# A change to a kernel

A Trainium2 kernel in raw Bass. Each change is traced through the code before it is run; then its result is given, and at the end why.

## The inputs

From the reference program:

~~~python
kernel_name = 'mk_conv_attn_hybrid_d4_conv_nchw128_r4_6cc230'
~~~

The reference program's inputs, by name, type and shape:

~~~text
x: float32 [32, 32, 16, 16]
L0_conv_g: float32 [32]
L0_conv_w_qkv: float32 [384, 32]
L0_conv_mem_kv: float32 [2, 4, 32, 4]
L0_conv_w_out: float32 [32, 128]
L0_conv_b_out: float32 [32]
L1_conv_weight_comp: float32 [32, 169]
L1_conv_kpe: float32 [1, 1, 51, 51]
L2_attn_v_matrix: float32 [4, 8, 1, 32, 32]
L2_attn_q_matrix: float32 [4, 8, 1, 32, 32]
L2_ffn_router_w: float32 [32, 8]
L2_ffn_router_b: float32 [8]
L2_ffn_expert_w: float32 [8, 32, 32]
L2_ffn_expert_b: float32 [8, 32]
L3_attn_Wq: float32 [32, 32]
L3_attn_bq: float32 [32]
L3_attn_Wk: float32 [32, 32]
L3_attn_bk: float32 [32]
L3_attn_Wv: float32 [32, 32]
L3_attn_bv: float32 [32]
L3_attn_Wu: float32 [32, 64]
L3_attn_bu: float32 [64]
L3_attn_pos_w: float32 [1023]
L3_attn_ln_gamma: float32 [64]
L3_attn_ln_beta: float32 [64]
L3_attn_Wf: float32 [64, 32]
L3_attn_bf: float32 [32]
L3_ffn_ffn_w1: float32 [33, 19, 32, 128]
L3_ffn_ffn_b1: float32 [33, 19, 128]
L3_ffn_ffn_w2: float32 [33, 19, 128, 32]
L3_ffn_ffn_b2: float32 [33, 19, 32]
L3_ffn_wq: float32 [33, 19, 32, 32]
L3_ffn_wk: float32 [33, 19, 32, 32]
L3_ffn_wv: float32 [33, 19, 32, 32]
L3_ffn_wo: float32 [33, 19, 32, 32]
L3_ffn_attn_mask: bool [33, 19]
L3_ffn_ffn_mask: bool [33, 19]
~~~

## The kernel

This version passes the check below. Parts that the changes do not touch are left out, as marked.

~~~python
import concourse.bass as bass
import numpy as np
from concourse import mybir
from contextlib import ExitStack
F32 = mybir.dt.float32
BF16 = mybir.dt.bfloat16
I32 = mybir.dt.int32
ALU = mybir.AluOpType
ACT = mybir.ActivationFunctionType
AXX = mybir.AxisListType.X
B, C, H, W = 32, 32, 16, 16
N = H * W
J, G = 4, 8
S = N // 128
COLS = G * N
CH = 512
NCH = COLS // CH
QN = 4
NQ = N // QN
HEADS, DH = 4, 32
MEM = 4
KS, CONV_P = 51, 13
R = H - 1
CLASSES = 9
CLASS0 = 2
CLASS_SPANS = [(-15, -8), (-7, -4), (-3, -2), (-1, -1), (0, 0), (1, 1), (2, 3), (4, 7), (8, 15)]
LAYERS, ZHEADS = 4, 8
# ... lines 28 to 34 stand in the diff
class Mem:
    pass
def gather_squares(pe, m, bank, sq, g, first, final):
    for q in range(QN):
        mm = pe.matmul(m.ps[32 * q:32 * q + 32, bank, 0:NQ], m.gather[:, g, :],
                       sq[:, g * N + q * NQ:g * N + (q + 1) * NQ], start=first, stop=final)
    return mm
SPREAD_SETS = ((0, 0, G // 2), (4, G // 2, G))
BANKS_FREE = NCH // 2
def spread_rows(pe, m, spread):
    for bank, g0, g1 in SPREAD_SETS:
# ... lines 46 to 51 left out
def spread_chunk(m, k):
    bank, g0, g1 = SPREAD_SETS[k // BANKS_FREE]
    at = (2 * k - g0) * NQ
# ... lines 55 to 60 left out
def token_norm(m, sem, name, parts, outs, eps, mean_w, gamma=None, ready=None):
# ... lines 62 to 71 left out
    ps = m.ps
# ... lines 73 to 104 left out
    def run_act(act):
# ... lines 106 to 110 left out
        act.activation(m.rstd[:, NQ:2 * NQ], ps[:, NCH, 0:NQ], ACT.Sqrt, bias=eps,
                       scale=1.0 / (C * n)).then_inc(std_ready, 1)
# ... lines 113 to 123 left out
def instance_norm(nc, m, sem, name, src, dst, src_loaded, beside_sp, first_act=None, beside_pool=None, then_act=None,
# ... lines 125 to 130 left out
    with nc.Block() as block:
        @block.vector
        def _(dve):
            for g in range(G):
                if src_loaded and g % 2 == 0:
                    dve.wait_ge(src_loaded[g // 2], 16)
                dve.bn_stats(m.bst[:, 6 * g:6 * g + 6], src[:, g * N:(g + 1) * N]).then_inc(stats, 1)
# ... lines 138 to 141 left out
            dve.reciprocal(m.inv8[:, :], m.std8[:, :]).then_inc(inv, 1)
            dve.wait_ge(inv, 1)
            for g in range(G):
                c = slice(g * N, (g + 1) * N)
                dve.tensor_scalar(dst[:, c], src[:, c], m.bag[:, 2 * g:2 * g + 1], m.inv8[:, g:g + 1],
                                  ALU.subtract, ALU.mult).then_inc(done, 1)
        @block.scalar
        def _(act):
# ... lines 150 to 152 left out
            act.activation(m.std8[:, :], m.bag[:, 1:2 * G:2], ACT.Sqrt, bias=m.eps[:, 0:1]).then_inc(std, 1)
# ... lines 154 to 162 left out
        if beside_pe:
            @block.tensor
            def _(pe):
# ... lines 166 to 191 stand in the diff
    qsum_ready = sem("la_qsum_ready")
    qinv_ready = sem("la_qinv_ready")
# ... lines 194 to 232 stand in the diff
                    mm = gather_squares(pe, m, 4, m.tmpB, g, g == 0, g == G - 1)
            mm.then_inc(norm2_ready, 1)
            pe.wait_ge(inv_ready, 2)
# ... lines 236 to 324 stand in the diff
            dve.reciprocal(m.rstd[:, 0:NQ], m.rstd[:, NQ:2 * NQ]).then_inc(inv_ready, 1)
            for k in range(NCH):
                c = slice(k * CH, (k + 1) * CH)
# ... lines 328 to 384 stand in the diff
                dve.wait_ge(out_ready, k + 1)
                dve.scalar_tensor_tensor(m.x[:, c], ps[:, k, :], m.bout[:, 0:1], m.x[:, c],
                                         ALU.add, ALU.add).then_inc(added, 1)
        @block.scalar
        def _(act):
            for k in range(NCH):
                c = slice(k * CH, (k + 1) * CH)
# ... lines 392 to 432 stand in the diff
            sp.dma_start(m.scratch_w, m.wclass[:, :, :]).then_inc(m.classes_stored, 16)
            sp.wait_ge(m.classes_stored, 16)
            sp.wait_ge(qt_copied, UN)
            for half, dst in enumerate((m.bl, m.br)):
                for q in range(8):
                    src = bass.AP(tensor=m.scratch_w.tensor, offset=m.scratch_w.offset + (q + half) * (2 * R + 1),
                                  ap=[[1, W], [CLASSES * (2 * R + 1), C], [1, W]])
# ... lines 440 to 463 stand in the diff
    zt = m.tmpA
    T = m.big
# ... lines 466 to 470 left out
    turned = sem("cv_turned")
    turned_copied = sem("cv_turned_copied")
# ... lines 473 to 480 left out
    with nc.Block() as block:
        @block.sync
        def _(sp):
            sp.wait_ge(turned_copied, 1)
            last = d.pos_w.shape[0] - 1
# ... lines 486 to 498 left out
        def _(pe):
# ... lines 500 to 504 left out
            pe.matmul(ps[:, 4, :], m.exchange[:, :], m.kmat_rev[:, :, :].rearrange("p s n -> p (s n)"),
                      start=True, stop=True).then_inc(turned, 1)
# ... lines 507 to 519 left out
            pe.matmul(ps[:, 5, :], m.exchange[:, :], m.relt[:, :, :].rearrange("p s n -> p (s n)"),
                      start=True, stop=True).then_inc(turned, 1)
# ... lines 522 to 565 left out
def linear_transformer(nc, m, sem):
    ps = m.ps
# ... lines 568 to 591 left out
    def half(t, hf):
# ... lines 593 to 721 left out
    ps = m.ps
# ... lines 723 to 797 left out
            def step(ins):
                nonlocal n
                ins.then_inc(steps, 1)
                n += 1
                dve.wait_ge(steps, n)
# ... lines 803 to 859 left out
    ps = m.ps
# ... lines 861 to 868 left out
    v_ready = sem("sa_v_ready")
# ... lines 870 to 880 left out
    order = [(g, h, jp) for g in range(G) for h in range(AH) for jp in range(2)]
# ... lines 882 to 884 left out
    LAG = 6
    def rows_of(j):
        return slice(32 * j, 32 * j + 32)
# ... lines 888 to 1100 left out
def routed_blocks(nc, m, sem):
    ps = m.ps
# ... lines 1103 to 1120 left out
    def rows_of(j):
        return slice(32 * j, 32 * j + 32)
# ... lines 1123 to 1132 left out
    def in_turns(eng, regs, body, turns=2):
# ... lines 1134 to 1145 left out
    with nc.Block() as block:
# ... lines 1147 to 1170 left out
        def _(pe):
            regs = registers(pe, "pe")
            def body(p):
# ... lines 1174 to 1233 left out
                def project(k, bank):
                    pe.wait_ge(old["z2_copied"], k + 1)
                    pe.matmul(ps[:, bank, :], m.sabd[:, :], h[:, k * CH:(k + 1) * CH],
                              start=True, stop=True).then_inc(sg["u_ready"], 1)
# ... lines 1238 to 1287 left out
                def feed_forward():
                    pe.wait_ge(sg["up_loaded"], 16)
                    def up(w):
                        k, j = divmod(w, J)
                        rows = slice(32 * j, 32 * j + 32)
# ... lines 1293 to 1337 left out
        def _(act):
            regs = registers(act, "act")
            def body(p):
                sg = sets[p]
                def attention():
# ... lines 1343 to 1345 left out
                    def copy_values(k, bank):
                        act.wait_ge(sg["vt_ready"], k + 1)
                        act.activation(vtok[:, k * CH:(k + 1) * CH], ps[:, bank, :], ACT.Copy).then_inc(sg["vt_copied"], 1)
# ... lines 1349 to 1364 left out
                def down(k):
                    act.wait_ge(sg["z2_ready"], k + 1)
                    act.activation(h[:, k * CH:(k + 1) * CH], ps[:, 7 - k % 2, :], ACT.Identity,
                                   bias=m.b2[:, p:p + 1]).then_inc(sg["z2_copied"], 1)
# ... lines 1369 to 1395 left out
        def _(pool):
# ... lines 1397 to 1399 left out
            def body(p):
                sg, old = sets[p], sets[1 - p]
                def split(g):
                    mx = m.mx[:, g, :].rearrange("p (j s) -> p s j", s=S)
                    part = [m.parts[:, g % 2, :, :, 3 * g + i] for i in range(3)]
# ... lines 1405 to 1407 left out
                    pool.tensor_copy(part[0], mx).then_inc(sg["parts"], 1)
                    pool.wait_ge(sg["parts"], 4 * g + 1)
                    pool.tensor_tensor(m.left[:, :, :], mx, part[0], ALU.subtract).then_inc(sg["parts"], 1)
                    pool.wait_ge(sg["parts"], 4 * g + 2)
                    pool.tensor_copy(part[1], m.left[:, :, :]).then_inc(sg["parts"], 1)
                    pool.wait_ge(sg["parts"], 4 * g + 3)
                    pool.tensor_tensor(part[2], m.left[:, :, :], part[1], ALU.subtract).then_inc(sg["parts"], 1)
                def normalise(g):
                    pool.wait_ge(sg["inv_done"], g + 1)
                    pool.tensor_tensor(h[:, g * N:(g + 1) * N], m.yz[:, g, 0:N], m.yz[:, g, N:2 * N],
                                       ALU.mult).then_inc(sg["y_done"], 1)
# ... lines 1419 to 1437 left out
        def _(dve):
            regs = registers(dve, "dve")
            def choose(p, again=True):
                n = 0
                def step(ins):
                    nonlocal n
                    ins.then_inc(ctl, 1)
                    n += 1
                    dve.wait_ge(ctl, n)
# ... lines 1447 to 1456 left out
                st = m.state[:, 4 * p:4 * p + 3]
# ... lines 1458 to 1534 left out
    with nc.Block() as block:
        @block.vector
        def _(dve):
            for k in range(NCH):
                c = slice(k * CH, (k + 1) * CH)
                dve.tensor_tensor(m.x[:, c], m.x[:, c], h[:, c], ALU.add).then_inc(added, 1)
# ... lines 1541 to 1548 left out
def place(nc, m, ctx):
    def sb(name, shape, dt=F32):
        return ctx.enter_context(nc.sbuf_tensor(name, shape, dt))
    m.ps = ctx.enter_context(nc.psum_tensor("ps", [128, 8, CH], F32))
    R_ = sb("R", [128, 4 * B * N])
    P_ = sb("P", [128, 2 * COLS])
    Q_ = sb("Q", [128, 2 * COLS])
    m.x = sb("x", [128, COLS])
    m.z = sb("z", [128, COLS])
    m.tmpA = sb("tmpA", [128, COLS])
    m.tmpB, m.rstd = Q_[:, 0:COLS], Q_[:, COLS:2 * COLS]
    def view(at, names, dims, dt=F32, base=R_):
        size = 1
        for d in dims:
            size *= d
        t = base[:, at:at + (size // 2 if dt == BF16 else size)]
        if dt != F32:
            t = t.bitcast(dt)
        if len(dims) == 1:
            return t
        letters = "abcde"[:len(dims)]
        kw = {letters[i]: dims[i] for i in range(1, len(dims))}
# ... lines 1571 to 1579 stand in the diff
    m.qv = view(at, "", [LAYERS * ZHEADS * (128 + 32)])
    m.qbd = view(at, "", [LAYERS, ZHEADS, 128]); at += LAYERS * ZHEADS * 128
# ... lines 1582 to 1588 left out
    at = 3 * r + COLS + 1024
# ... lines 1590 to 1592 left out
    at = 0
# ... lines 1594 to 1611 left out
    m.atab = view(3 * r, "", [512])
    m.sel = view(3 * r, "", [G, 128], BF16)
    m.parts = view(3 * r + 1792, "", [2, S, J, 32], BF16)
    m.mrow = view(3 * r + 2048, "", [2, N], BF16)
    m.mx = view(3 * r + 2304, "", [G, J * S])
    m.left = view(3 * r + 2368, "", [S, J])
    m.z1 = view(2 * r - 8 * CH, "", [8, CH])
    def packed(t, dims_of):
        out, at = [], 0
        for dims in dims_of:
            out.append(view(at, "", dims, base=t))
            at += int(np.prod(dims))
# ... lines 1624 to 1631 stand in the diff
     m.bet, m.bu, m.bf, m.bqk, m.wqkbd, m.wvbd, m.rwbd, m.wubd, m.wfbd, revop, revstep, m.hcol) = packed(
        m.lasting, [[128], [128], [128], [AH, 32], [32], [E], [J], [E], [C], [C], [2], [2], [2], [1], [2],
# ... lines 1634 to 1637 left out
    m.identb = sb("identb", [128, 128], BF16)
    m.blkmean = sb("blkmean", [128, 128])
    m.blkmean64 = sb("blkmean64", [128, 128])
# ... lines 1641 to 1643 left out
    m.gs = sb("gs", [128, 1])
    m.small = sb("small", [128, 4])
    m.warm = sb("warm", [1, 1])
    m.bst = sb("bst", [128, 6 * G])
    m.bag = sb("bag", [128, 2 * G])
# ... lines 1649 to 1659 stand in the diff
    m.bl = view(3 * r, "", [C, W])
    m.br = view(3 * r + CH, "", [C, W])
    m.bparts = (view(0, "", [3, CH], BF16, base=P_), view(3 * r + 3200, "", [3, CH], BF16))
    m.onehot = (view(3 * r + 3200 + 768, "", [23 * W], BF16), view(3 * r + 3200 + 768 + 192, "", [23 * W], BF16))
# ... lines 1664 to 1668 left out
    at = COLS + 12 * N + 6 * CH + 2 * N
# ... lines 1670 to 1675 left out
    m.b1 = sb("b1", [128, 2])
    m.b2 = sb("b2", [128, 2])
    m.state = sb("state", [1, 8], I32)
    m.packed = sb("packed", [1, 1], I32)
# ... lines 1680 to 1687 left out
    m.base = view(2 * r + 5120, "", [NB + 1, NOPS])[0:1]
# ... lines 1689 to 1693 left out
def load_first(nc, m, sem, d):
    x_loaded = [sem(f"ld_x_loaded_{k}") for k in range(NCH)]
    set_up = sem("ld_set_up")
    def start_sp(sp):
        src = d.x.rearrange("(g j) c n -> (j c) g n", j=J)
        for k in range(NCH):
            sp.dma_start(m.x[:, k * CH:(k + 1) * CH].rearrange("p (g n) -> p g n", g=2),
                         src[:, 2 * k:2 * k + 2, :]).then_inc(x_loaded[k], 16)
        for s in range(S):
            for y in range(H // S):
                first = KS // 2 - R
                src = toeplitz_rows(d.kpe, (first + y + (S - 1 - s) * (H // S)) * KS + first, 1,
# ... lines 1706 to 1717 stand in the diff
        pool.memset(m.eps[:, 1:2], EPS_A).then_inc(set_up, 1)
        pool.memset(m.ones32[:, :], 1.0).then_inc(set_up, 1)
        pool.memset(m.lim[:, :], float(SPAN)).then_inc(set_up, 1)
    instance_norm(nc, m, sem, "gn0", m.x, m.z, x_loaded, start_sp, start_act, set_values)
def load_second(nc, m, sem, d):
    def start(sp):
        sp.dma_start(m.qv[:, :], d.qv).then_inc(m.loaded, 16)
        sp.dma_start(m.ew4[:, :, :], d.ew4).then_inc(m.loaded, 16)
        sp.dma_start(m.sele32[:, :, :], d.sele).then_inc(m.loaded, 16)
        sp.dma_start(m.masks[:, :, :], d.masks).then_inc(m.loaded, 16)
        sp.wait_ge(m.loaded_kpe, 16 * S * (H // S))
    cast = sem("l2_cast")
    left = sem("l2_left")
    rest = [t[:, :, :].rearrange("p c x -> p (c x)") for t in (m.bl, m.br)]
    def first_parts(act):
        for s, t in enumerate((m.ol, m.orr)):
            act.activation(m.onehot[s][:, :], t[:, :], ACT.Copy).then_inc(cast, 1)
        act.wait_ge(m.loaded_classes, 16 * 16)
        for s in range(2):
            act.activation(m.bparts[s][:, 0, :], rest[s], ACT.Copy).then_inc(cast, 1)
    def second_parts(act):
        for s in range(2):
            act.wait_ge(left, s + 1)
            act.activation(m.bparts[s][:, 1, :], rest[s], ACT.Copy).then_inc(cast, 1)
    def leave(pool):
        pool.wait_ge(m.loaded_classes, 16 * 16)
        for s in range(2):
            pool.wait_ge(cast, s + 3)
            pool.tensor_tensor(rest[s], rest[s], m.bparts[s][:, 0, :], ALU.subtract).then_inc(left, 1)
        for s in range(2):
            pool.wait_ge(cast, s + 5)
            pool.tensor_tensor(m.bparts[s][:, 2, :], rest[s], m.bparts[s][:, 1, :], ALU.subtract).then_inc(left, 1)
    instance_norm(nc, m, sem, "gn1", m.x, m.z, None, start, first_parts, leave, second_parts,
                  lambda pe: keep_busy(pe, m, 7, 8))
def prepare(dve, m, made):
    n = 0
    def step(ins):
        nonlocal n
# ... lines 1756 to 1763 stand in the diff
        step(dve.tensor_copy(m.ebpart[:, i, :], m.ebrep[:, :]))
        step(dve.tensor_tensor(m.ebrep[:, :], m.ebrep[:, :], m.ebpart[:, i, :], ALU.subtract))
        step(dve.tensor_tensor(m.ebbd[:, i, :].rearrange("p (j c) -> p j c", j=J),
                               m.ebpart[:, i, None, :].broadcast_to([128, J, C]),
# ... lines 1768 to 1778 left out
    base = m.base[:, :, :]
# ... lines 1780 to 1785 left out
def conv_attn_hybrid(nc, d):
    m = Mem()
    with ExitStack() as ctx:
        def stages(*runs, last=False):
            sems = []
            with ExitStack() as own:
                def sem(name):
                    sems.append(own.enter_context(nc.semaphore(name)))
                    return sems[-1]
# ... lines 1795 to 1815 left out
        m.scratch_w = nc.dram_tensor("scratch_w", [C, CLASSES, 2 * R + 1], F32, kind="Internal").ap()
# ... lines 1817 to 1820 left out
        m.loaded = ctx.enter_context(nc.semaphore("loaded"))
        m.loaded_classes = ctx.enter_context(nc.semaphore("loaded_classes"))
        m.classes_stored = ctx.enter_context(nc.semaphore("classes_stored"))
# ... lines 1824 to 1828 left out
def constants():
    import numpy as np
    p = np.arange(128)
    f = np.float32
# ... lines 1833 to 1839 stand in the diff
           "hcol": (p[:, None] % 32 // AHD == np.arange(AH)[None, :]).astype(f),
           "revop": (64 - np.arange(NOPS))[None, :].astype(f),
           "revstep": (64 - np.arange(NB + 1))[None, :].astype(f)}
    part, j, e = p // 32, p // E % J, p % E
# ... lines 1844 to 1849 left out
    own = (p[:, None] // C == b[None, :] % J)[:, None, :] & (b[None, None, :] // J == np.arange(G)[None, :, None])
# ... lines 1851 to 1858 left out
    for name, first, lo in (("ol", 0, -R), ("orr", 1, -R + 8)):
# ... lines 1860 to 1866 left out
def kernel(**inputs):
# ... lines 1868 to 1872 left out
    def tile(t):
        return np.tile(t, (J, 1))
# ... lines 1875 to 1879 left out
    def rows(t, n=128):
        return np.repeat(t.reshape(1, -1), n, axis=0)
    def below(t):
        return np.concatenate([t, np.zeros((128 - t.shape[0], t.shape[1]), t.dtype)])
    c = constants()
    eb, ew = a["L2_ffn_expert_b"], a["L2_ffn_expert_w"]
# ... lines 1886 to 1892 stand in the diff
               c["jmask"], rows(a["L2_ffn_router_b"]), np.tile(eb, (128 // E, 1)), rows(a["L3_attn_bv"]),
               tile(a["L3_attn_ln_gamma"].reshape(2, C).T), tile(a["L3_attn_ln_beta"].reshape(2, C).T),
               tile(a["L3_attn_bu"].reshape(2, C).T), tile(a["L3_attn_bf"].reshape(C, 1)),
# ... lines 1896 to 1929 left out
~~~

## The check

Each version is built for the chip and then run in the instruction-level simulator with its race detector on. The run must end, and the outputs must be finite and agree with the reference within bounds. A version can fail by a data race, a semaphore race, a deadlock, NaN or inf, wrong values, a read of memory that it has not written, or a refusal by the build. The simulator fills memory that was never written with NaN and refuses most reads of bytes that still belong to an earlier tile.

## Change 1, to the kernel above

~~~diff
--- before.py
+++ after.py
@@ -28,7 +28,7 @@
 E = 8
 AH, AHD = 4, 8
 NB, NOPS, HID = 33, 19, 128
-EARLY = 128 + 2 * 23 * W + 384 + C + MEM + 128 + B + 2 + CONV_P ** 2
+EARLY = 128 + 2 * 23 * W + 384 + C + MEM + 128 + MEM + 2 + CONV_P ** 2
 LASTING = 3 * 128 + AH * 32 + 32 + E + J + E + 2 * C + 9 + 7 * 128 + J * E + NOPS + NB + 1 + AH
 TOP, SPAN = 64, 8192
 EPS_GN, EPS_T, EPS_A = 1e-5, 1e-5, 1e-3
@@ -166,26 +166,40 @@
                 beside_pe(pe)
 def linear_attention(nc, m, sem):
     ps = m.ps
-    UN = G // 2 * J
-    LAG = 8
-    ek, ekt, vt, qt, qf = m.r0, m.r1, m.r2, m.r3, m.r0
-    xn = m.tmpA
+    UN = G * S
+    RND = 4
+    xn, ek, qt, qf = m.tmpA, m.ek, m.qtok, m.r0
     squared = sem("la_squared")
     norm2_ready = sem("la_norm2_ready")
     norm_ready = sem("la_norm_ready")
     inv_ready = sem("la_inv_ready")
     spread = sem("la_spread")
     w_scaled = sem("la_w_scaled")
+    wo_spread = sem("la_wo_spread")
+    wvo_ready = sem("la_wvo_ready")
+    wvo_made = sem("la_wvo_made")
     xn_ready = sem("la_xn_ready")
-    proj_ready = sem("la_proj_ready")
-    wvq_made = sem("la_wvq_made")
     classes = sem("la_classes")
+    ones_set = sem("la_ones_set")
+    memmax_ready = sem("la_memmax_ready")
+    memexp_done = sem("la_memexp_done")
+    mem_ready = sem("la_mem_ready")
+    mem_copied = sem("la_mem_copied")
+    w2mem_ready = sem("la_w2mem_ready")
+    w2mem_copied = sem("la_w2mem_copied")
+    kproj_ready = sem("la_kproj_ready")
     kmax_ready = sem("la_kmax_ready")
-    knegmax_ready = sem("la_knegmax_ready")
+    km_ready = sem("la_km_ready")
+    parts = sem("la_parts")
+    turned = sem("la_turned")
+    turned_copied = sem("la_turned_copied")
+    f_done = sem("la_f_done")
+    memterm = sem("la_memterm")
+    v_ready = sem("la_v_ready")
+    v_copied = sem("la_v_copied")
+    k_ready = sem("la_k_ready")
     kexp_done = sem("la_kexp_done")
-    kt_ready = sem("la_kt_ready")
-    kt_copied = sem("la_kt_copied")
-    v_copied = sem("la_v_copied")
+    q_ready = sem("la_q_ready")
     qmax_ready = sem("la_qmax_ready")
     qsub_done = sem("la_qsub_done")
     qexp_done = sem("la_qexp_done")
@@ -194,39 +208,32 @@
     qnorm_done = sem("la_qnorm_done")
     qt_ready = sem("la_qt_ready")
     qt_copied = sem("la_qt_copied")
-    memmax_ready = sem("la_memmax_ready")
-    memshift_done = sem("la_memshift_done")
-    memexp_done = sem("la_memexp_done")
-    memsum = sem("la_memsum")
-    memt_ready = sem("la_memt_ready")
-    memt_copied = sem("la_memt_copied")
-    memv_masked = sem("la_memv_masked")
-    ctx_ready = sem("la_ctx_ready")
-    ctx_copied = sem("la_ctx_copied")
     w2_ready = sem("la_w2_ready")
+    w2_summed = sem("la_w2_summed")
+    kinv_ready = sem("la_kinv_ready")
     w2_scaled = sem("la_w2_scaled")
     out_ready = sem("la_out_ready")
     added = sem("la_added")
-    order = [("k", u) for u in range(UN)] + [(p, u) for u in range(UN) for p in ("q", "v")]
-    def bank_free(eng, w):
-        if w >= 4:
-            p, u = order[w - 4]
-            if p == "k":
-                eng.wait_ge(kexp_done, 2 * (u + 1))
-            elif p == "v":
-                eng.wait_ge(v_copied, u + 1)
-            else:
-                eng.wait_ge(qsub_done, u + 1)
-    def unit(u):
-        return u % 4, 2 * (u // 4)
-    def tile(t, u):
-        g, s = divmod(u, S)
-        return t[:, :, :].rearrange("p (j g) n -> p j g n", j=J)[:, :, g, s * 128:(s + 1) * 128]
+    W2_BANKS = ((4, 0, 15), (5, 15, 30), (6, 30, 32))
+    def rows_of(j):
+        return slice(32 * j, 32 * j + 32)
+    def tokens(u):
+        return slice(u * 128, (u + 1) * 128)
     def by_head(t):
         return t.rearrange("p (j h) -> p j h", j=J)
+    def q_unit(u):
+        return qt[:, u, :, :].rearrange("p j (h d) -> p j h d", h=HEADS)
+    def q_bank(u):
+        i = u % RND
+        return ps[:, 0:4, i * 128:(i + 1) * 128].rearrange("p j (h d) -> p j h d", h=HEADS)
+    def q_stat(t, u):
+        return t[:, 16 * u:16 * u + 16]
     with nc.Block() as block:
         @block.tensor
         def _(pe):
+            pe.wait_ge(wo_spread, 1)
+            pe.matmul(ps[:, 7, 0:128], m.wvt[:, :], m.wobd[:, :], start=True, stop=True)
+            pe.matmul(ps[0:MEM, 7, 128:256], m.memvt[:, :], m.wobd[:, :], start=True, stop=True).then_inc(wvo_ready, 1)
             for k in range(NCH):
                 pe.wait_ge(squared, k + 1)
                 for g in (2 * k, 2 * k + 1):
@@ -236,89 +243,126 @@
             spread_rows(pe, m, spread)
             pe.wait_ge(w_scaled, 1)
             pe.wait_ge(xn_ready, NCH)
-            def project(w):
-                p, u = order[w]
-                j, g = unit(u)
-                rows = slice(32 * j, 32 * j + 32)
-                bank_free(pe, w)
-                if p == "k":
-                    mm = pe.matmul(ps[:, w % 4, :], m.wqkv[rows, 128:256], xn[rows, g * N:(g + 2) * N],
-                                   start=True, stop=True)
-                else:
-                    if w == UN:
-                        pe.wait_ge(wvq_made, 2)
-                    mm = pe.matmul(ps[:, w % 4, :], xn[:, u * 128:(u + 1) * 128], m.wvq[:, "vq".index(p), :],
-                                   start=True, stop=True)
-                mm.then_inc(proj_ready, 1)
-            def transposes(p, u):
-                j, g = unit(u)
-                if p == "k":
-                    if u >= 4:
-                        pe.wait_ge(kt_copied, u - 3)
-                    pe.wait_ge(kexp_done, 2 * (u + 1))
-                    src, ready = ek, kt_ready
-                else:
-                    if u < 4:
-                        pe.wait_ge(kt_copied, UN)
-                    else:
-                        pe.wait_ge(qt_copied, u - 3)
-                    pe.wait_ge(qnorm_done, u + 1)
-                    src, ready = qt, qt_ready
-                for q in range(4):
-                    b, s = (j * G + g + q // 2, q % 2) if p == "k" else (q * G + u // S, u % S)
-                    mm = pe.transpose(ps[:, 4 + u % 4, q * 128:(q + 1) * 128],
-                                      src[:, b, s * 128:(s + 1) * 128], m.ident[:, :])
-                mm.then_inc(ready, 1)
-            for w in range(3 * UN + LAG):
-                if w < 3 * UN:
-                    project(w)
-                if 4 <= w < UN + 4:
-                    transposes("k", w - 4)
-                if w == UN + 5:
-                    pe.wait_ge(memexp_done, 1)
-                    pe.wait_ge(kt_copied, UN)
-                    pe.transpose(ps[:, 4, 0:128], m.em[:, :], m.ident[:, :]).then_inc(memt_ready, 1)
-                if w == UN + 6:
-                    pe.wait_ge(memt_copied, 1)
-                if w >= UN + LAG and (w - UN - LAG) % 2 == 0:
-                    transposes("q", (w - UN - LAG) // 2)
-            pe.wait_ge(memv_masked, 1)
+            pe.wait_ge(wvo_made, 2)
+            def key_maxima(w):
+                j, g = w % J, 2 * (w // J)
+                if w >= J:
+                    pe.wait_ge(kmax_ready, w - J + 1)
+                pe.matmul(ps[:, j, :], m.wqkv[rows_of(j), 128:256], xn[rows_of(j), g * N:(g + 2) * N],
+                          start=True, stop=True).then_inc(kproj_ready, 1)
+            def value_round(r):
+                if r:
+                    pe.wait_ge(v_copied, RND * r)
+                for i in range(RND):
+                    for j in range(J):
+                        mm = pe.matmul(ps[:, 4 + j, i * 128:(i + 1) * 128], xn[rows_of(j), tokens(RND * r + i)],
+                                       m.wvo[rows_of(j), :], start=True, stop=True)
+                mm.then_inc(v_ready, 1)
+            def key_round(r):
+                if r:
+                    pe.wait_ge(kexp_done, 2 * r)
+                for i in range(RND):
+                    u = RND * r + i
+                    for j in range(J):
+                        o = ps[:, 4 + j, i * 128:(i + 1) * 128]
+                        pe.matmul(o, m.lsel[rows_of(j), u // S, :], m.kmrow[rows_of(j), :], start=True, stop=False)
+                    for j in range(J):
+                        o = ps[:, 4 + j, i * 128:(i + 1) * 128]
+                        mm = pe.matmul(o, xn[rows_of(j), tokens(u)], m.wqkv[rows_of(j), 128:256],
+                                       start=False, stop=True)
+                mm.then_inc(k_ready, 1)
+            def query_round(r):
+                if r:
+                    pe.wait_ge(qsub_done, RND * r)
+                for i in range(RND):
+                    for j in range(J):
+                        mm = pe.matmul(ps[:, j, i * 128:(i + 1) * 128], xn[rows_of(j), tokens(RND * r + i)],
+                                       m.wqkv[rows_of(j), 0:128], start=True, stop=True)
+                mm.then_inc(q_ready, 1)
+            def query_transposes(u):
+                pe.wait_ge(qnorm_done, u + 1)
+                if u:
+                    pe.wait_ge(qt_copied, u)
+                for j in range(J):
+                    mm = pe.transpose(ps[:, 7, j * 128:(j + 1) * 128], qt[:, u, j, :], m.ident[:, :])
+                mm.then_inc(qt_ready, 1)
+            def context(first, end):
+                for bank, b0, b1 in W2_BANKS:
+                    for b in range(max(first, b0), min(end, b1)):
+                        g, j = divmod(b, J)
+                        for s in range(S):
+                            u = S * g + s
+                            for h in range(HEADS):
+                                mm = pe.matmul(ps[rows_of(h), bank, (b - b0) * 33:(b - b0 + 1) * 33],
+                                               ek[:, u, j, rows_of(h)], m.vtok1[u][:, j, h, :],
+                                               start=(s == 0), stop=(s == S - 1))
+                        if b == b1 - 1:
+                            mm.then_inc(w2_ready, 1)
+            for r in range(NCH):
+                for i in range(J):
+                    key_maxima(J * r + i)
+                value_round(r)
+            pe.wait_ge(kmax_ready, UN)
+            query_round(0)
+            pe.wait_ge(parts, 4)
             pe.wait_ge(v_copied, UN)
+            pe.transpose(ps[:, 4, 0:64].bitcast(BF16), m.kparts[:, :, :].rearrange("p j r -> p (j r)"),
+                         m.identb[:, :]).then_inc(turned, 1)
+            pe.wait_ge(memexp_done, 1)
+            pe.transpose(ps[0:MEM, 5, 0:128], m.kem[:, :], m.ident[:, :]).then_inc(mem_ready, 1)
+            pe.wait_ge(mem_copied, 1)
+            for h in range(HEADS):
+                mm = pe.matmul(ps[rows_of(h), 6, 0:33], m.kemt[:, rows_of(h)], m.memvo[:, h, :],
+                               start=True, stop=True)
+            mm.then_inc(w2mem_ready, 1)
+            pe.wait_ge(turned_copied, 1)
+            pe.wait_ge(w2mem_copied, 1)
+            key_round(0)
+            key_round(1)
+            query_round(1)
+            key_round(2)
+            key_round(3)
+            pe.wait_ge(ones_set, 1)
+            pe.wait_ge(kexp_done, 2 * NCH)
+            for u in range(0, 4):
+                query_transposes(u)
+            query_round(2)
+            context(0, 8)
+            for u in range(4, 8):
+                query_transposes(u)
+            query_round(3)
+            context(8, 16)
+            for u in range(8, 12):
+                query_transposes(u)
+            context(16, 32)
+            for u in range(12, 16):
+                query_transposes(u)
             pe.wait_ge(qsub_done, UN)
-            pe.wait_ge(qt_copied, UN)
-            for q in range(B // 4 + 2):
-                if q < B // 4:
-                    if q >= 4:
-                        pe.wait_ge(ctx_copied, q - 3)
-                    for i in range(4):
-                        b = 4 * q + i
-                        o = ps[:, q % 4, i * 128:(i + 1) * 128]
-                        for s in range(S):
-                            pe.matmul(o, vt[:, b, s * 128:(s + 1) * 128], ekt[:, b, s * 128:(s + 1) * 128],
-                                      start=(s == 0), stop=False)
-                        mm = pe.matmul(o, m.memv_b[:, b, :], m.emt[:, :], start=False, stop=True)
-                    mm.then_inc(ctx_ready, 1)
-                if q >= 2:
-                    pe.wait_ge(ctx_copied, q - 1)
-                    for b in range(4 * (q - 2), 4 * (q - 1)):
-                        mm = pe.matmul(ps[:, 4 + b // 16, (b % 16) * 32:(b % 16) * 32 + 32], m.ct[:, b, :],
-                                       m.wo[:, :], start=True, stop=True)
-            mm.then_inc(w2_ready, 1)
             pe.wait_ge(w2_scaled, 1)
             for k in range(NCH):
+                pe.wait_ge(qt_copied, 4 * (k + 1))
                 for h in range(2):
                     for j in range(J):
-                        b = j * G + 2 * k + h
-                        mm = pe.matmul(ps[32 * j:32 * j + 32, k, h * N:(h + 1) * N], m.w2[:, b, :], qf[:, b, :],
-                                       start=True, stop=True)
+                        g = 2 * k + h
+                        mm = pe.matmul(ps[rows_of(j), k, h * N:(h + 1) * N], m.w2[:, g * J + j, :],
+                                       qf[:, j * G + g, :], start=True, stop=True)
                 mm.then_inc(out_ready, 1)
         @block.vector
         def _(dve):
             own = sem("la_dve")
-            dve.tensor_reduce(m.small[:, 0:1], m.memk[:, :], AXX, ALU.max).then_inc(memmax_ready, 1)
+            dve.tensor_tensor(m.wobd[:, :].rearrange("p (h c) -> p h c", h=HEADS),
+                              m.wo[:, None, :].broadcast_to([128, HEADS, C]),
+                              m.blkone[:, 0:128:C].unsqueeze(2).broadcast_to([128, HEADS, C]),
+                              ALU.mult).then_inc(wo_spread, 1)
+            dve.tensor_reduce(m.small[:, 0:1], m.memk[:, :], AXX, ALU.max).then_inc(own, 1)
             dve.tensor_scalar(m.gs[:, :], m.gcol[:, :], float(C) ** 0.5, None, ALU.mult).then_inc(own, 1)
-            dve.wait_ge(own, 1)
+            dve.wait_ge(own, 2)
+            dve.tensor_scalar(m.small[:, 1:2], m.small[:, 0:1], -1.0, None, ALU.mult).then_inc(memmax_ready, 1)
             dve.tensor_scalar(m.wqkv[:, :], m.wqkv[:, :], m.gs[:, 0:1], None, ALU.mult).then_inc(w_scaled, 1)
+            dve.wait_ge(wvo_ready, 1)
+            dve.tensor_scalar(m.wvo[:, :], ps[:, 7, 0:128], m.gs[:, 0:1], None, ALU.mult).then_inc(wvo_made, 1)
+            dve.tensor_copy(m.memvo[:, :, 0:C], ps[0:MEM, 7, 128:256].rearrange("p (h c) -> p h c", h=HEADS))\
+                .then_inc(wvo_made, 1)
             dve.wait_ge(norm_ready, 1)
             dve.tensor_scalar(m.rstd[:, NQ:2 * NQ], m.rstd[:, NQ:2 * NQ], 1e-12, None, ALU.max).then_inc(inv_ready, 1)
             dve.wait_ge(inv_ready, 1)
@@ -328,57 +372,49 @@
                 dve.wait_ge(spread, k // BANKS_FREE + 1)
                 dve.tensor_tensor(by_quarter(xn[:, c]), by_quarter(m.z[:, c]), spread_chunk(m, k),
                                   ALU.mult).then_inc(xn_ready, 1)
-            dve.wait_ge(memmax_ready, 1)
-            for u in range(UN):
-                j, g = unit(u)
+            for w in range(UN):
+                j, g = w % J, 2 * (w // J)
                 b = j * G + g
-                dve.wait_ge(proj_ready, u + 1)
+                dve.wait_ge(kproj_ready, w + 1)
                 dve.tensor_reduce(m.kmax[:, b:b + 2], ps[:, j, :].rearrange("p (a n) -> p a n", a=2),
                                   AXX, ALU.max).then_inc(kmax_ready, 1)
-                dve.wait_ge(kmax_ready, u + 1)
-                dve.tensor_scalar(m.knegmax[:, b:b + 2], m.kmax[:, b:b + 2], m.small[:, 0:1], -1.0,
-                                  ALU.max, ALU.mult).then_inc(knegmax_ready, 1)
-            dve.wait_ge(knegmax_ready, UN)
-            dve.tensor_tensor(m.em[:, :].rearrange("p (b m) -> p b m", m=MEM),
-                              m.memk[:, None, :].broadcast_to([128, B, MEM]),
-                              m.knegmax[:, :, None].broadcast_to([128, B, MEM]), ALU.add).then_inc(memshift_done, 1)
-            def normalise(u):
-                q = tile(qt, u).rearrange("p j (h d) -> p j h d", h=HEADS)
-                st = slice(16 * u, 16 * u + 16)
+            dve.wait_ge(kmax_ready, UN)
+            dve.tensor_scalar(m.kmax[:, :], m.kmax[:, :], m.small[:, 0:1], None, ALU.max).then_inc(km_ready, 1)
+            def subtract_maxima(u):
+                dve.tensor_reduce(by_head(q_stat(m.qmax, u)), q_bank(u), AXX, ALU.max).then_inc(qmax_ready, 1)
+                dve.wait_ge(qmax_ready, u + 1)
+                dve.tensor_tensor(q_unit(u), q_bank(u),
+                                  by_head(q_stat(m.qmax, u)).unsqueeze(3).broadcast_to([128, J, HEADS, DH]),
+                                  ALU.subtract).then_inc(qsub_done, 1)
+            def invert_sums(u):
                 dve.wait_ge(qexp_done, u + 1)
-                dve.tensor_reduce(by_head(m.qsum[:, st]), q, AXX, ALU.add).then_inc(qsum_ready, 1)
+                dve.tensor_reduce(by_head(q_stat(m.qsum, u)), q_unit(u), AXX, ALU.add).then_inc(qsum_ready, 1)
                 dve.wait_ge(qsum_ready, u + 1)
-                dve.reciprocal(m.qinv[:, st], m.qsum[:, st]).then_inc(qinv_ready, 1)
-            for u in range(UN):
-                p = ps[:, (UN + 2 * u) % 4, :].rearrange("p (j h d) -> p j h d", j=J, d=DH)
-                st = slice(16 * u, 16 * u + 16)
-                dve.wait_ge(proj_ready, UN + 2 * u + 1)
-                dve.tensor_reduce(by_head(m.qmax[:, st]), p, AXX, ALU.max).then_inc(qmax_ready, 1)
-                dve.wait_ge(qmax_ready, u + 1)
-                q = tile(qt, u).rearrange("p j (h d) -> p j h d", h=HEADS)
-                dve.tensor_tensor(q, p, by_head(m.qmax[:, st]).unsqueeze(3).broadcast_to([128, J, HEADS, DH]),
-                                  ALU.subtract).then_inc(qsub_done, 1)
-                if u >= 1:
-                    normalise(u - 1)
-            normalise(UN - 1)
-            dve.wait_ge(memexp_done, 1)
-            dve.tensor_reduce(m.memsum[:, :], m.em[:, :].rearrange("p (b m) -> p b m", m=MEM), AXX,
-                              ALU.add).then_inc(memsum, 1)
-            dve.wait_ge(memsum, 1)
-            dve.wait_ge(kexp_done, 2 * UN)
-            dve.tensor_tensor(m.ksum[:, :], m.ksum[:, :], m.memsum[:, :], ALU.add).then_inc(memsum, 1)
-            dve.wait_ge(memsum, 2)
-            dve.reciprocal(m.ksum[:, :], m.ksum[:, :]).then_inc(memsum, 1)
-            dve.wait_ge(memsum, 3)
-            dve.tensor_scalar(m.ksum[:, :], m.ksum[:, :], float(DH) ** -0.5, None, ALU.mult).then_inc(memsum, 1)
-            dve.wait_ge(m.classes_stored, 16)
-            for q in range(B // 4):
-                dve.wait_ge(ctx_ready, q + 1)
-                dve.tensor_tensor(m.ct[:, 4 * q:4 * q + 4, :], ps[:, q % 4, :].rearrange("p (b d) -> p b d", b=4),
-                                  m.blkone[:, None, :].broadcast_to([128, 4, 128]), ALU.mult).then_inc(ctx_copied, 1)
-            dve.wait_ge(memsum, 4)
-            dve.wait_ge(w2_ready, 1)
-            dve.tensor_tensor(m.w2[:, :, :], ps[:, 4:6, :].rearrange("p a (b c) -> p (a b) c", c=C),
+                dve.reciprocal(q_stat(m.qinv, u), q_stat(m.qsum, u)).then_inc(qinv_ready, 1)
+            for r in range(NCH):
+                dve.wait_ge(q_ready, r + 1)
+                for i in range(RND):
+                    subtract_maxima(RND * r + i)
+                    if r == 0 and i == 0:
+                        dve.wait_ge(turned, 1)
+                        dve.tensor_copy(m.kmrow[:, :], ps[:, 4, 0:64].bitcast(BF16)).then_inc(turned_copied, 1)
+                        dve.wait_ge(mem_ready, 1)
+                        dve.tensor_copy(m.kemt[:, :], ps[0:MEM, 5, 0:128]).then_inc(mem_copied, 1)
+                        dve.wait_ge(w2mem_ready, 1)
+                        dve.tensor_copy(m.w2mem[:, :], ps[:, 6, 0:33]).then_inc(w2mem_copied, 1)
+                for i in range(RND):
+                    invert_sums(RND * r + i)
+            dve.wait_ge(memterm, 2)
+            for n, (bank, b0, b1) in enumerate(W2_BANKS):
+                dve.wait_ge(w2_ready, n + 1)
+                dve.tensor_tensor(m.w2sum[:, b0:b1, :], ps[:, bank, 0:(b1 - b0) * 33].rearrange("p (b c) -> p b c", c=33),
+                                  m.kmem[:, b0:b1, :], ALU.add).then_inc(w2_summed, 1)
+            dve.wait_ge(w2_summed, 3)
+            dve.reciprocal(m.ksum[:, :].unsqueeze(2), m.w2sum[:, :, C:C + 1]).then_inc(kinv_ready, 1)
+            dve.wait_ge(kinv_ready, 1)
+            dve.tensor_scalar(m.ksum[:, :], m.ksum[:, :], float(DH) ** -0.5, None, ALU.mult).then_inc(kinv_ready, 1)
+            dve.wait_ge(kinv_ready, 2)
+            dve.tensor_tensor(m.w2[:, :, :], m.w2sum[:, :, 0:C],
                               m.ksum[:, :, None].broadcast_to([128, B, C]), ALU.mult).then_inc(w2_scaled, 1)
             for k in range(NCH):
                 c = slice(k * CH, (k + 1) * CH)
@@ -392,41 +428,41 @@
                 act.activation(m.tmpB[:, c], m.z[:, c], ACT.Square).then_inc(squared, 1)
             act.wait_ge(norm2_ready, 1)
             act.activation(m.rstd[:, NQ:2 * NQ], ps[:, 4, 0:NQ], ACT.Sqrt).then_inc(norm_ready, 1)
-            def copy_transposed(p, u):
-                j, g = unit(u)
-                b = j * G + g
-                if p == 0:
-                    act.wait_ge(kt_ready, u + 1)
-                    act.activation(ekt[:, b:b + 2, :].rearrange("p b n -> p (b n)"), ps[:, 4 + u % 4, :],
-                                   ACT.Copy).then_inc(kt_copied, 1)
-                else:
-                    act.wait_ge(qt_ready, u + 1)
-                    act.activation(tile(qf, u), ps[:, 4 + u % 4, :].rearrange("p (j n) -> p j n", j=J),
-                                   ACT.Copy).then_inc(qt_copied, 1)
-            for u in range(UN + 5):
-                if u < UN:
-                    j, g = unit(u)
-                    act.wait_ge(knegmax_ready, u + 1)
-                    for i in range(2):
-                        b = j * G + g + i
-                        act.activation(ek[:, b, :], ps[:, j, i * N:(i + 1) * N], ACT.Exp, bias=m.knegmax[:, b:b + 1],
-                                       accum_out=m.ksum[:, b:b + 1]).then_inc(kexp_done, 1)
-                if u >= 5:
-                    copy_transposed(0, u - 5)
-            act.wait_ge(memshift_done, 1)
-            act.activation(m.em[:, :], m.em[:, :], ACT.Exp).then_inc(memexp_done, 1)
-            for u in range(UN + 4):
-                if u < UN:
-                    act.wait_ge(qsub_done, u + 1)
-                    act.activation(tile(qt, u), tile(qt, u), ACT.Exp).then_inc(qexp_done, 1)
-                    act.wait_ge(proj_ready, UN + 2 * u + 2)
-                    act.activation(tile(vt, u), ps[:, (UN + 2 * u + 1) % 4, :].rearrange("p (j n) -> p j n", j=J),
-                                   ACT.Copy).then_inc(v_copied, 1)
-                if u == 2:
-                    act.wait_ge(memt_ready, 1)
-                    act.activation(m.emt[:, :], ps[:, 4, 0:128], ACT.Copy).then_inc(memt_copied, 1)
-                if u >= 4:
-                    copy_transposed(1, u - 4)
+            act.wait_ge(memmax_ready, 1)
+            act.activation(m.kem[:, :], m.memk[:, :], ACT.Exp, bias=m.small[:, 1:2]).then_inc(memexp_done, 1)
+            def copy_values(u):
+                i = u % RND
+                act.activation(m.vtok1[u][:, :, :, 0:C],
+                               ps[:, 4:8, i * 128:(i + 1) * 128].rearrange("p j (h c) -> p j h c", h=HEADS),
+                               ACT.Copy).then_inc(v_copied, 1)
+            def key_exponentials(r, a):
+                act.activation(ek[:, RND * r:RND * (r + 1), 2 * a:2 * a + 2, :].rearrange("p u j d -> p j u d"),
+                               ps[:, 4 + 2 * a:6 + 2 * a, :].rearrange("p j (u d) -> p j u d", u=RND),
+                               ACT.Exp).then_inc(kexp_done, 1)
+            def query_exponentials(u):
+                act.wait_ge(qsub_done, u + 1)
+                act.activation(qt[:, u, :, :], qt[:, u, :, :], ACT.Exp).then_inc(qexp_done, 1)
+            def copy_queries(u):
+                g, s = divmod(u, S)
+                act.wait_ge(qt_ready, u + 1)
+                act.activation(qf[:, :, :].rearrange("p (j g) n -> p j g n", j=J)[:, :, g, s * 128:(s + 1) * 128],
+                               ps[:, 7, :].rearrange("p (j n) -> p j n", j=J), ACT.Copy).then_inc(qt_copied, 1)
+            for r in range(NCH):
+                act.wait_ge(v_ready, r + 1)
+                for i in range(RND):
+                    copy_values(RND * r + i)
+            act.wait_ge(km_ready, 1)
+            act.activation(m.kfac[:, :], m.kmax[:, :], ACT.Exp, bias=m.small[:, 0:1], scale=-1.0).then_inc(f_done, 1)
+            for r in range(NCH):
+                act.wait_ge(k_ready, r + 1)
+                for a in range(2):
+                    key_exponentials(r, a)
+                for u in (2 * r, 2 * r + 1):
+                    query_exponentials(u)
+            for u in range(UN):
+                copy_queries(u)
+                if 8 + u < UN:
+                    query_exponentials(8 + u)
         @block.sync
         def _(sp):
             sp.wait_ge(classes, CLASSES)
@@ -440,24 +476,43 @@
                     sp.dma_start(dst[16 * q:16 * q + 16, :, :], src).then_inc(m.loaded_classes, 16)
         @block.gpsimd
         def _(pool):
-            pool.wait_ge(w_scaled, 1)
-            for i, at in enumerate((2 * 128, 0)):
-                pool.tensor_tensor(m.wvq[:, i, :].rearrange("p (j n) -> p j n", j=J),
-                                   m.wqkv[:, at:at + 128].unsqueeze(1).broadcast_to([128, J, 128]),
-                                   m.blkone[:, 0:128:C].unsqueeze(2).broadcast_to([128, J, 128]),
-                                   ALU.mult).then_inc(wvq_made, 1)
+            built = sem("la_pool")
+            pool.tensor_copy(m.identb[:, :], m.ident[:, :]).then_inc(built, 1)
+            pool.memset(m.memvo[:, :, C:C + 1], 1.0).then_inc(built, 1)
+            pool.memset(m.kparts[:, :, :], 0.0).then_inc(built, 1)
+            for u in range(UN):
+                last = pool.memset(m.vtok1[u][:, :, :, C:C + 1], 1.0)
+            last.then_inc(ones_set, 1)
             wc = m.wcomp[:, :].rearrange("c (a b) -> c a b", a=CONV_P)
             for q, (lo, hi) in enumerate(CLASS_SPANS):
                 n = hi - lo + 1
                 pool.tensor_copy(m.wclass[:, :, R - hi:R - lo + 1],
                                  wc[:, CLASS0:CLASS0 + CLASSES, CLASS0 + q:CLASS0 + q + 1]
                                  .broadcast_to([C, CLASSES, n])).then_inc(classes, 1)
-            pool.tensor_tensor(m.memv_b[:, :, :], m.memv[:, None, :].broadcast_to([128, B, 128]),
-                               m.memmask[:, :, None].broadcast_to([128, B, 128]), ALU.mult).then_inc(memv_masked, 1)
+            km = m.kmax[:, :].rearrange("p (j g) -> p j g", j=J)
+            left = m.kleft[:, :].rearrange("p (j g) -> p j g", j=J)
+            part = [m.kparts[:, :, i:3 * G:3] for i in range(3)]
+            pool.wait_ge(built, 3)
+            pool.wait_ge(km_ready, 1)
+            pool.tensor_copy(part[0], km).then_inc(parts, 1)
+            pool.wait_ge(parts, 1)
+            pool.tensor_tensor(left, km, part[0], ALU.subtract).then_inc(parts, 1)
+            pool.wait_ge(parts, 2)
+            pool.tensor_copy(part[1], left).then_inc(parts, 1)
+            pool.wait_ge(parts, 3)
+            pool.tensor_tensor(part[2], left, part[1], ALU.subtract).then_inc(parts, 1)
+            pool.wait_ge(f_done, 1)
+            pool.wait_ge(w2mem_copied, 1)
+            for half in range(2):
+                g = slice(half * G // 2, (half + 1) * G // 2)
+                pool.tensor_tensor(m.kmem[:, half * B // 2:(half + 1) * B // 2, :].rearrange("p (g j) c -> p g j c", j=J),
+                                   m.kfac[:, :].rearrange("p (j g) -> p g j", j=J)[:, g, :].unsqueeze(3)
+                                   .broadcast_to([128, G // 2, J, 33]),
+                                   m.w2mem[:, None, None, :].broadcast_to([128, G // 2, J, 33]),
+                                   ALU.mult).then_inc(memterm, 1)
             for u in range(UN):
-                q = tile(qt, u).rearrange("p j (h d) -> p j h d", h=HEADS)
                 pool.wait_ge(qinv_ready, u + 1)
-                pool.tensor_tensor(q, q, by_head(m.qinv[:, 16 * u:16 * u + 16]).unsqueeze(3)
+                pool.tensor_tensor(q_unit(u), q_unit(u), by_head(q_stat(m.qinv, u)).unsqueeze(3)
                                    .broadcast_to([128, J, HEADS, DH]), ALU.mult).then_inc(qnorm_done, 1)
 def peripheral_convolution(nc, m, sem, d):
     ps = m.ps
@@ -1571,9 +1626,25 @@
         return t.rearrange(f"p ({' '.join(letters)}) -> p {' '.join(letters)}", **kw)
     r = B * N
     m.r0, m.r1, m.r2, m.r3 = (view(i * r, "", [B, N]) for i in range(4))
-    m.memv_b = view(0, "", [B, 128], base=P_)
-    m.wvq = view(COLS + 1024, "", [2, 512], base=Q_)
-    m.ct = view(0, "", [B, 128], base=Q_)
+    m.ek = view(r, "", [G * S, J, 128])
+    m.qtok = view(3 * r, "", [G * S, J, 128])
+    m.vtok1 = [view(2 * r + u * 528, "", [J, HEADS, 33]) for u in range(G * S - 1)] + [
+        view(1536, "", [J, HEADS, 33], base=P_)]
+    m.lsel = view(1024, "", [G, 128], BF16, base=P_)
+    m.lsel32 = view(1024, "", [G * 64], base=P_)
+    at = 2064
+    m.kparts = view(at, "", [J, 32], BF16, base=P_); at += 64
+    m.kleft = view(at, "", [B], base=P_); at += B
+    m.kmrow = view(at, "", [128], BF16, base=P_); at += 64
+    m.wobd = view(at, "", [128], base=P_); at += 128
+    m.wvo = view(at, "", [128], base=P_); at += 128
+    m.memvo = view(at, "", [HEADS, 33], base=P_)[0:MEM]; at += HEADS * 33
+    m.kem = view(at, "", [MEM], base=P_); at += MEM
+    m.kemt = view(at, "", [128], base=P_)[0:MEM]; at += 128
+    m.w2mem = view(at, "", [33], base=P_); at += 33
+    m.kfac = view(at, "", [B], base=P_); at += B
+    m.kmem = view(0, "", [B, 33], base=Q_)
+    m.w2sum = view(B * 33, "", [B, 33], base=Q_)
     m.big = view(0, "", [S, H, CH])
     m.co = view(3 * r + 4608, "", [C // 4, N])
     at = 2 * r
@@ -1624,8 +1695,8 @@
         assert at == t.shape[1]
         return out
     m.early = sb("early", [128, EARLY])
-    (m.exchange, m.ol, m.orr, m.wqkv, m.wo, m.memk, m.memv, m.memmask, m.gcol, m.bout, wcomp) = packed(
-        m.early, [[128], [23 * W], [23 * W], [384], [C], [MEM], [128], [B], [1], [1], [CONV_P * CONV_P]])
+    (m.exchange, m.ol, m.orr, m.wqkv, m.wo, m.memk, m.wvt, m.memvt, m.gcol, m.bout, wcomp) = packed(
+        m.early, [[128], [23 * W], [23 * W], [384], [C], [MEM], [128], [MEM], [1], [1], [CONV_P * CONV_P]])
     m.wcomp = wcomp[0:C]
     m.lasting = sb("lasting", [128, LASTING])
     (m.ident, m.blkone, m.causal, m.headmask, m.ident32, m.rank, m.jmask, m.rb, m.ebrep, m.bv, m.gam,
@@ -1649,11 +1720,7 @@
     m.std8 = sb("std8", [128, G])
     m.inv8 = sb("inv8", [128, G])
     m.kmax = sb("kmax", [128, B])
-    m.knegmax = sb("knegmax", [128, B])
     m.ksum = sb("ksum", [128, B])
-    m.memsum = sb("memsum", [128, B])
-    m.em = m.blkmean
-    m.emt = m.blkmean64
     m.qmax, m.qsum, m.qinv = (m.z[:, i * 256:(i + 1) * 256] for i in range(3))
     m.w2 = view(0, "", [B, C], base=P_)
     m.wclass = view(COLS + 512, "", [CLASSES, 2 * R + 1], base=Q_)[0:C]
@@ -1706,12 +1773,13 @@
                                     (W, [[KS, H], [1, W]]))
                 sp.dma_start(m.kmat_rev[16 * y:16 * y + 16, s, :].rearrange("p (y x) -> p y x", y=H),
                              src).then_inc(m.loaded_kpe, 16)
-        sp.wait_ge(m.loaded, 16 * 4)
+        sp.wait_ge(m.loaded, 16 * 5)
     def start_act(act):
         act.dma_start(m.gather[:, :, :], d.gather).then_inc(m.loaded, 16)
         act.dma_start(m.scatter[:, :, :], d.scatter).then_inc(m.loaded, 16)
         act.dma_start(m.early[:, :], d.early).then_inc(m.loaded, 16)
         act.dma_start(m.lasting[:, :], d.lasting).then_inc(m.loaded, 16)
+        act.dma_start(m.lsel32[:, :], d.atab).then_inc(m.loaded, 16)
         act.wait_ge(set_up, 4)
     def set_values(pool):
         pool.memset(m.eps[:, 0:1], EPS_GN).then_inc(set_up, 1)
@@ -1756,8 +1824,7 @@
         ins.then_inc(made, 1)
         n += 1
         dve.wait_ge(made, n)
-    dve.wait_ge(m.loaded, 16 * 8)
-    step(dve.tensor_copy(m.identb[:, :], m.ident[:, :]))
+    dve.wait_ge(m.loaded, 16 * 9)
     step(dve.tensor_scalar(m.blkmean[:, :], m.blkone[:, :], 1.0 / C, None, ALU.mult))
     step(dve.tensor_scalar(m.blkmean64[:, :], m.blkone[:, :], 0.5 / C, None, ALU.mult))
     for i in range(3):
@@ -1833,7 +1900,6 @@
     out = {"ident": np.eye(128, dtype=f),
            "blkone": (p[:, None] // 32 == p[None, :] // 32).astype(f),
            "causal": (p[:, None] <= p[None, :]).astype(f),
-           "memmask": (p[:, None] // MEM == np.arange(B)[None, :]).astype(f),
            "exchange": np.eye(128, dtype=f)[::-1],
            "ident32": (p[:, None] % 32 == np.arange(32)[None, :]).astype(f),
            "rank": np.broadcast_to(np.arange(E, 0, -1), (128, E)).astype(f),
@@ -1886,7 +1952,7 @@
     wu, wf = a["L3_attn_Wu"], a["L3_attn_Wf"]
     early = [c["exchange"], c["ol"], c["orr"], tile(a["L0_conv_w_qkv"].T), a["L0_conv_w_out"].T,
              a["L0_conv_mem_kv"][0].reshape(HEADS * DH, MEM),
-             np.tile(a["L0_conv_mem_kv"][1].transpose(2, 0, 1).reshape(MEM, HEADS * DH), (B, 1)), c["memmask"],
+             np.tile(a["L0_conv_w_qkv"][2 * HEADS * DH:], (1, J)), a["L0_conv_mem_kv"][1].reshape(HEADS * DH, MEM),
              tile(a["L0_conv_g"].reshape(C, 1)), tile(a["L0_conv_b_out"].reshape(C, 1)),
              below(a["L1_conv_weight_comp"])]
     lasting = [c["ident"], c["blkone"], c["causal"], c["headmask"].reshape(128, -1), c["ident32"], c["rank"],
~~~

### Trace

1. The hunks in order.
 - EARLY: `B` becomes `MEM`, because `memvt` replaces `memmask`.
 - Names in `linear_attention`: `UN = G * S` = 16, `RND = 4`, new semaphores, `W2_BANKS`, `q_bank`, `q_stat`.
 - PE body: `wvo` products in bank 7; key maxima in banks 0-3; value rounds and key rounds in banks 4-7; query rounds in banks 0-3; query transposes in bank 7; contexts in banks 4, 5, 6.
 - DVE body: `wobd`, `wvo`, `memvo`, maxima, query subtraction, `w2sum`, `w2`.
 - ACT body: `kem`, value copies, `kfac`, key and query exponentials, query copies.
 - Pool body: `identb`, ones columns, `kparts` split, `kmem`, `qnorm_done`.
 - `place`: new views in R_, P_, Q_; `knegmax`, `memsum`, `em`, `emt` go.
 - `load_first`: a fifth load, `lsel32` from `d.atab`. `prepare`: waits 16 * 9 and no longer writes `identb`. Host arrays follow.

2. Layout. r = 8192. `ek` takes r..2r, `qtok` 3r..4r, and `vtok1` 2r + 15 * 528 = 2r + 7920, inside r2. In P_, `w2` is 0..1024, `lsel` 1024..1536, the last `vtok1` 1536..2064, and the rest ends at 2064+64+32+64+128+128+132+4+128+33+32 = 2809, below 4096. In Q_, `kmem` is 0..1056 and `w2sum` 1056..2112; the latter covers `rstd[:, 0:64]`, read long before. `wclass` begins at 2560. No overlap of live data appears.

3. Load counts. `load_first` raises `m.loaded` by 5 * 16 and `load_second` by 4 * 16, which meets `16 * 9`. The `early` widths match: `wvt` is [128, 32] tiled to 128 columns, `memvt` is [128, 4]. Consistent.

4. Start of PE and DVE. `wobd` is written before `wo_spread`; PE fills bank 7; DVE waits `wvo_ready`, reads it twice and raises `wvo_made` to 2. Could a later PE write to bank 7 meet those reads? `spread_rows` follows `pe.wait_ge(inv_ready, 2)`, and both increments come after the reads in the DVE queue, which the Trainium skill gives as strict FIFO; value rounds also follow `pe.wait_ge(wvo_made, 2)`. `own` reaches 2 before either scalar result is used.

5. Key maxima and values. Key w = 0..3 goes to banks 0..3 with row tile j in its own bank; w = 4 waits `kmax_ready` 1, and w = 15 waits 12. Value round 1 waits `v_copied` 4, round 3 waits 12. Row tile j writes bank 4 + j, so row tiles do not share a bank, as the Trainium skill's PSUM page requires. ACT's value copies read banks 4-7 only after `v_ready`.

6. Are the memory terms complete before use? `parts` 4 follows `pool.wait_ge(built, 3)`, so `identb`, the ones of `memvo` and the zeros of `kparts` are written. The transpose output is BF16 through a bitcast, matching its input. `kmrow`, `kemt` and `w2mem` are copied under `turned`, `mem_ready`, `w2mem_ready`, and PE waits `turned_copied` and `w2mem_copied` before banks 4-7 are rewritten by `key_round(0)`. The sign held in `lsel` is on a line left out.

7. First rounds across engines. `query_round(0)` makes `q_ready` 1; DVE runs `subtract_maxima(0..3)`, `qsub_done` = 4. ACT after `k_ready` 1 raises `kexp_done` to 2 and does query exponentials 0, 1. `key_round(1)` waits `kexp_done` 2. ACT r = 1 does exponentials 2, 3, so DVE passes `invert_sums(0..3)`. `query_round(1)` waits `qsub_done` 4 and gives `q_ready` 2; DVE reaches `qsub_done` = 8. `key_round(2)` and `key_round(3)` wait `kexp_done` 4 and 6. ACT r = 2, 3 do exponentials 4..7. All of this proceeds: `kexp_done` = 8, `qexp_done` = 8, and DVE then stands at r = 2 on `dve.wait_ge(q_ready, 3)`.

8. Who raises `q_ready` to 3? Only `query_round(2)`, which PE issues after
 `for u in range(0, 4): query_transposes(u)`.
 That loop waits `qnorm_done` u + 1, and `if u: pe.wait_ge(qt_copied, u)`. Pool passes `f_done` and `w2mem_copied`, so `qnorm_done` reaches 8; that half does not block.

9. What raises `qt_copied` meanwhile? ACT runs
 `for u in range(UN): copy_queries(u)` then `if 8 + u < UN: query_exponentials(8 + u)`.
 Trip u = 0: `copy_queries(0)` waits `qt_ready` 1, which PE gives from transpose 0, and raises `qt_copied` to 1. Then `query_exponentials(8)` executes `act.wait_ge(qsub_done, 9)`, while `qsub_done` is 8.
 PE: transpose 1 waits `qt_copied` 1, passes, and gives `qt_ready` 2. Transpose 2 waits `qt_copied` 2. That increment belongs to `copy_queries(1)`, which stands behind the waiting `query_exponentials(8)` in ACT's stream.

10. Can `qsub_done` become 9 another way? Its only increment is in `subtract_maxima`, called for u = 8 in DVE's r = 2 after `q_ready` 3. `q_ready` 3 needs `query_round(2)`, which follows transposes 2 and 3. The chain is closed: ACT waits DVE (`qsub_done` 9), DVE waits PE (`q_ready` 3), PE waits ACT (`qt_copied` 2). Could ACT go past its wait? The Trainium skill's PSUM page gives ScalarE a strict FIFO queue, so `copy_queries(1)` cannot overtake. Could PE go past its own? The tensor engine page lets only weight loads be pulled ahead; matmuls and transposes stay in program order, so `query_round(2)` cannot overtake transpose 2. Pool holds `qnorm_done` at 8, and SP waits `qt_copied` 16; neither helps.

11. Remaining places, briefly. `context(0, 8)` writes bank 4 after `kexp_done` 8 and `ones_set`; banks 4-6 are clear of the bank 7 transposes. The W2 widths are 15 * 33 = 495 columns, inside 512. `w2sum` follows `memterm` 2 and the three `w2_ready` increments. The final products wait `qt_copied` 4(k+1). Pool touches only SBUF in every new line, and DMA none of PSUM. The `kmem` product has three free dims. Nothing here fails earlier than step 9.

12. Forecast. The cycle of step 10 depends on no timing: each wait lies on a fixed program order, and the counts 8, 2 and 1 are the most those semaphores reach. No printed line shows a race, an unwritten read or an illegal operand before it. The run is expected to stop with PE at transpose 2, ACT at exponential 8 and DVE at query round 2.

Verdict before the run: it deadlocks (chance of passing: 3 in 100).

### Result

The version deadlocked.

~~~text
DeadlockException: Deadlock detected!
simulate(): machine quiescent with 45 timeline(s) still parked — deadlock:
  core 0 I-1042: parked on SemWait { wait: SyncWait { sync_type: semaphore, id: 144, ant_name: Some("la_q_ready"), wait_mode: sem_ge_imm, wait_value: Some(3), wait_reg: None }, receive_overhead_ns: 7 }
  core 0 I-1183: parked on SemWait { wait: SyncWait { sync_type: semaphore, id: 146, ant_name: Some("la_qsub_done"), wait_mode: sem_ge_imm, wait_value: Some(9), wait_reg: None }, receive_overhead_ns: 8 }
[cut]
~~~

## Trying a fix

Steps 8 to 10 found this fault: the message's `la_q_ready` 3 and `la_qsub_done` 9 are their parked waits. The message is cut before PE's wait. `query_round(3)` behind transposes 4 to 7 repeats the slip against `qsub_done` 13, so both rounds must precede those transposes.

~~~diff
--- before.py
+++ after.py
@@ -325,11 +325,11 @@
             pe.wait_ge(ones_set, 1)
             pe.wait_ge(kexp_done, 2 * NCH)
+            query_round(2)
             for u in range(0, 4):
                 query_transposes(u)
-            query_round(2)
             context(0, 8)
+            query_round(3)
             for u in range(4, 8):
                 query_transposes(u)
-            query_round(3)
             context(8, 16)
             for u in range(8, 12):
~~~

`query_round(2)` needs only `qsub_done` 8, and `query_round(3)` needs 12, which DVE reaches before it inverts sums 8 to 11. Exponentials 8 and 12 then find their scores, so ACT reaches the later copies. Banks 0-3 stay guarded by the same waits and the transposes stay in bank 7. The remaining risk is a race or wrong value in the rest of the large rewrite, such as the left-out sign of `lsel`, which the deadlock hid. Chance of passing: 84 in 100.

The patched version passed the check.

The pass confirms that both circular waits are gone, though the patched version was not run on a chip. It cures the fault by order alone. Against "so both rounds must precede those transposes": `query_round(3)` has to precede only transpose 6, as `query_round(2)` has to precede only transpose 2, and regrouping ACT's copies and exponentials in fours is another place to mend. In exchange, PE issues transposes 0 to 3 only after its wait for `qsub_done` 8, and transposes 4 to 7 only after its wait for `qsub_done` 12.

## Why change 1 failed

The deciding rule is the program order in the code. The Trainium skill makes ScalarE strict FIFO and keeps matmuls in program order, so a chip would hang too (not run). Before the change, `project(w)` ran `LAG` = 8 trips ahead of the query transposes, and ACT's loop put the exponential of u ahead of the copy of u - 4, so no copy stood behind an exponential whose scores needed that copy.

The trace in hindsight. The forecast of a deadlock was right. Step 10 decided it, on the counts of steps 7 to 9. The message shows the waits of DVE and ACT directly; PE's wait stays an inference from the code. The trace did not name the same cycle one group later, at `query_round(3)`; the first cycle hid it. Step 6 left the content of `lsel` open because its lines are left out. The failing run does not settle that; the pass of the patched version, which differs only in the order of PE's query rounds, does as far as the check goes.

To carry over. When a change interleaves two kinds of work on one in-order engine, take each wait in its first trips and check that its increment does not need a later instruction of that same engine. Then do the same for the next group. Here the repair put each PE query round ahead of the transposes whose copies ACT queues behind that round's exponentials.
